# A change to a kernel

A Trainium2 kernel in raw Bass. Each change is traced through the code before it is run; then its result is given, and at the end why.

## The inputs

From the reference program:

~~~python
kernel_name = 'mk_audio_tower_d2_tok_audfeat768_r4_24239d'
~~~

The reference program's inputs, by name, type and shape:

~~~text
x: float32 [4, 64, 750]
L0_tok_w_t3: float32 [1, 4, 3]
L0_tok_b_t3: float32 [1]
L0_tok_w_c3: float32 [1, 4, 3]
L0_tok_b_c3: float32 [1]
L0_tok_w_t5: float32 [1, 4, 5]
L0_tok_b_t5: float32 [1]
L0_tok_w_c5: float32 [1, 4, 5]
L0_tok_b_c5: float32 [1]
L0_tok_w_t7: float32 [1, 4, 7]
L0_tok_b_t7: float32 [1]
L0_tok_w_c7: float32 [1, 4, 7]
L0_tok_b_c7: float32 [1]
L0_attn_Wq: float32 [192, 192]
L0_attn_Wk: float32 [192, 192]
L0_attn_Wv: float32 [192, 192]
L0_attn_Wo: float32 [192, 192]
L0_ffn_norm_w: float32 [192]
L0_ffn_router_w: float32 [8, 192]
L0_ffn_gate_w: float32 [8, 384, 192]
L0_ffn_up_w: float32 [8, 384, 192]
L0_ffn_down_w: float32 [8, 192, 384]
L1_attn_wq: float32 [192, 768]
L1_attn_wk: float32 [192, 768]
L1_attn_wv: float32 [192, 768]
L1_attn_wproj: float32 [768, 192]
L1_attn_bproj: float32 [192]
L1_attn_rk_v: float32 [30, 64]
L1_attn_rk_h: float32 [30, 64]
L1_attn_rv_v: float32 [30, 64]
L1_attn_rv_h: float32 [30, 64]
L1_ffn_Ws: float32 [192, 8]
L1_ffn_bs: float32 [8]
L1_ffn_W1: float32 [8, 192, 768]
L1_ffn_b1: float32 [8, 768]
L1_ffn_W2: float32 [8, 768, 192]
L1_ffn_b2: float32 [8, 192]
~~~

## The kernel

This version passes the check below. Parts that the changes do not touch are left out, as marked.

~~~python
import itertools
import numpy as np
import concourse.bass as bass
from concourse import mybir
from contextlib import ExitStack
F32 = mybir.dt.float32
F32R = mybir.dt.float32r
I32 = mybir.dt.int32
U32 = mybir.dt.uint32
ALU = mybir.AluOpType
ACT = mybir.ActivationFunctionType
AX = mybir.AxisListType
# ... lines 13 to 137 left out
        S = sb("S", [128, L])
# ... lines 139 to 658 left out
    name, top, S, turns, rest = cfg.name, cfg.top, cfg.tiles, cfg.turns, cfg.rest
# ... lines 660 to 1306 left out
                        v.tensor_tensor(y[:, j, :], psY[:, 0:E], b2[:, bass.ds(here, 1), :].rearrange(
                            "p o e -> p (o e)"), ALU.add).then_inc(s_b2, 1)
                        dve.wait_ge(s_b2, RING * i + (j + 1))
                        dve.wait_ge(s_hr, RING * i + (j + 1))
                        v.scalar_tensor_tensor(y[:, j, :], y[:, j, :], prob[:, bass.ds(RING * i + j, 1)],
                                               hres[:, j, :], ALU.mult, ALU.add).then_inc(s_y, 1)
                    if j < ahead:
                        hidden_columns(i, j + 1)
            if cfg.gated:
                for j in range(2):
                    rest_of_tokens(0, j)
            owner = None if cfg.gated else nc.vector.alloc_register(f"{name}_expert")
            if cfg.gated:
                gated_hidden(0, 0)
            else:
                dve.wait_ge(s_eid, 1)
                dve.wait_ge(s_prob, 1)
                link(v.tensor_copy(prob[:], psY[:, 256:256 + S]))
                for x in range(1, PARTS):
                    link(v.tensor_tensor(prob[:], prob[:], psY[:, 256 + x * S:256 + (x + 1) * S], ALU.add))
            hidden_columns(0, 0)
            with dve.Fori(0, turns) as i:
                turn(i, RING, RING)
            turn(turns, rest, rest - 1)
def moe_inputs(f):
    t = np.ascontiguousarray
    gu = np.concatenate([f["L0_ffn_gate_w"], f["L0_ffn_up_w"]], axis=1)
    def router(w):
        out = np.zeros((96, 2, 32), w.dtype)
        out[:, :, 0:NE] = w.reshape(2, 96, NE).transpose(1, 0, 2)
        return out
    return {
        "m0_wr": router(f["L0_ffn_router_w"].T),
        "m0_row": f["L0_ffn_norm_w"],
        "m0_w1": t(gu.transpose(2, 0, 1)),
        "m0_w2": t(f["L0_ffn_down_w"].transpose(2, 0, 1).reshape(3, 128, NE, E).transpose(1, 2, 0, 3)),
        "m1_wr": router(f["L1_ffn_Ws"]),
        "m1_row": f["L1_ffn_bs"],
        "m1_w1": t(f["L1_ffn_W1"].transpose(1, 0, 2)),
        "m1_b1": f["L1_ffn_b1"],
        "m1_w2": t(f["L1_ffn_W2"].reshape(NE, 6, 128, E).transpose(2, 0, 1, 3)),
        "m1_b2": t(f["L1_ffn_b2"].reshape(NE * E)),
# ... lines 1349 to 1355 stand in the diff
PART = (0, L - HP)
NPR = HG // 2
NVG = -(-(L - 1) // GRID)
SCALE = HD ** -0.5
RV, RH, ONE, DEN = 64, 96, 127, 95
CLS = 28 * 20 + 27
V_SETS = [(range(a, min(a + 6, NVG - 1)), GRID) for a in range(0, NVG - 1, 6)] \
    + [(range(NVG - 1, NVG), L - 1 - GRID * (NVG - 1))]
FULL = L - 1 - GRID * (NVG - 1)
H_SETS = [(range(a, min(a + 6, FULL)), NVG) for a in range(0, FULL, 6)] \
    + [(range(a, min(a + 6, GRID)), NVG - 1) for a in range(FULL, GRID, 6)]
NV, NHS = len(V_SETS), len(H_SETS)
NSET = 1 + NV + NHS
TABLE_SETS = (
    ("v", ((range(0, 6), GRID), (range(6, 12), GRID))),
    ("v", ((range(12, 18), GRID), (range(18, 24), GRID))),
    ("v", ((range(24, NVG - 1), GRID), (range(NVG - 1, NVG), FULL))),
    ("h", ((range(0, 6), NVG), (range(6, 12), NVG))),
    ("h", ((range(12, 16), NVG), (range(16, FULL), NVG))),
    ("h", ((range(FULL, 24), NVG - 1), (range(24, GRID), NVG - 1))),
)
NTS = len(TABLE_SETS) + 1
TERMS = ((0, 0), (1, 0), (0, 1), (2, 2), (3, 2))
HALF2 = HALF + 1
def relative_inputs(f):
    def rows(table, n, g):
        at = np.zeros(n, int) if g is None else np.clip(np.arange(n) - g, -REACH, REACH) + REACH + 1
        return table[at]
    out = {}
    for key, v, hh in (("rq", f["L1_attn_rk_v"], f["L1_attn_rk_h"]), ("rv", f["L1_attn_rv_v"], f["L1_attn_rv_h"])):
        for side, table, n, count in (("v", v, NVG, NVG), ("h", hh, GRID, GRID)):
            t = np.zeros((128, count + 1, 64), table.dtype)
            for g in range(count + 1):
                r = np.concatenate([rows(table, n, None if g == 0 else g - 1), table[0:1]])
                if key == "rq":
                    t[0:64, g, 0:n + 1] = r.T
                    t[64:128, g, 32:33 + n] = r.T
                else:
                    at = RV if side == "v" else RH
                    t[at:at + n + 1, g] = r
                    if side == "v":
                        t[0:64, g] = np.eye(64, dtype=table.dtype)
# ... lines 1398 to 1452 left out
def window_attention(nc, keep, A, h, ident, W4, room, share, Y0, s_back):
    ctx = ExitStack()
    with ctx:
# ... lines 1456 to 1519 left out
        def _(sp):
# ... lines 1521 to 1537 left out
            def turn(i, last_batch):
                wait = waiter(sp, i)
                for half in range(2):
# ... lines 1541 to 1560 left out
                    wait("row_scores", u0 * CH + AHEAD)
# ... lines 1562 to 1576 left out
                    elif not last_batch:
# ... lines 1578 to 1631 left out
            wait("table_product", half * NTS + m + 1)
            copy(work[RV:RV + NVG + 1, par::2, L - 1], t_banks[m % 4][32 * par:32 * par + NVG + 1, 0:NPR])
            copy(work[RH:RH + GRID + 1, par::2, L - 1], t_banks[m % 4][32 * par:32 * par + GRID + 1, NPR:2 * NPR]
                 ).then_inc(sg[done], 1)
        @block.tensor
        def _(pe):
            def turn_tokens(i, g):
                wait = waiter(pe, i)
                for c in (2 * g, 2 * g + 1):
                    wait("tokens_normal", c + 1)
                    at = c % 2 * P
                    nc.tensor.transpose(psM[:, g % 2, at:at + P], nb[:, c, 0:128], ident[0:P, 0:P])
                    last = nc.tensor.transpose(psM[0:64, g % 2, 2 * P + at:3 * P + at], nb[:, c, 128:E],
                                               ident[0:P, 0:P])
                last.then_inc(sg["tokens_turned"], 1)
            def project(weights, pr, a, shift, done):
                lo = a * (HALF - 1) + shift
                for x, (k, m) in enumerate(TERMS):
                    last = nc.tensor.matmul(psM[:, a, 0:HALF2], weights[:, k, pr * 128:pr * 128 + 128],
                                            hn[:, m, lo:lo + HALF2], start=(x == 0), stop=(x == len(TERMS) - 1))
                last.then_inc(sg[done], 1)
            def keys_part(i, half, n):
                wait = waiter(pe, i)
                if n == 0:
                    pe.wait_ge(s_wkv, 64 * i + 32 * half + 16)
                    wait("columns_ready", 3)
                elif n == 4 or n == 5:
                    wait("pairs_ready", half * 6 + n + 1)
                elif n >= 2:
                    wait("khi_ready", half * 6 + n - 1)
                    wait("klo_ready", half * 6 + n - 1)
                project(wkv, n // 2, n % 2, 0, "k_product")
            def queries_part(i, half, n):
                wait = waiter(pe, i)
                if n == 0:
                    pe.wait_ge(s_wq, 32 * i + 16 * (half + 1))
                if n < 2:
                    wait("khi_ready", half * 6 + n + 3)
                    wait("klo_ready", half * 6 + n + 3)
                else:
                    wait("pairs_ready", half * 6 + n - 1)
# ... lines 1673 to 1693 stand in the diff
                wait("out_dve", half * HG + HG)
                wait("out_act", half * HG + HG)
                for par in range(2):
                    nc.tensor.matmul(r_banks[0][64 * par:64 * par + 64, 0:NPR], rv[0:RH, 0, :],
                                     work[0:RH, par::2, L - 1], start=True, stop=False)
                for par in range(2):
                    last = nc.tensor.matmul(r_banks[0][64 * par:64 * par + 64, 0:NPR], rv[RH:128, 0, :],
                                            work[RH:128, par::2, CLS], start=False, stop=True)
                last.then_inc(sg["rel_product"], 1)
                for m, (gs, n) in enumerate(V_SETS):
                    if m == 3:
                        wait("rel_h_added", half * (NHS + 1) + 1)
                    if m > 3:
                        wait("rel_v_copied", half * NV + m - 3)
                    for a, g in enumerate(gs):
                        for par in range(2):
                            last = nc.tensor.matmul(
                                r_banks[(1 + m) % 4][64 * par:64 * par + 64, a * NPR * n:(a + 1) * NPR * n],
                                rv[0:RH, g + 1, :], group_tokens(work[0:RH, par::2, :], "v", g, n),
                                start=True, stop=True)
                    last.then_inc(sg["rel_product"], 1)
                for m, (gs, n) in enumerate(H_SETS):
                    if m < 4:
                        wait("rel_v_copied", half * NV + NV + m - 3)
                    else:
                        wait("rel_h_added", half * (NHS + 1) + m - 2)
                    for a, g in enumerate(gs):
                        for par in range(2):
                            last = nc.tensor.matmul(
                                r_banks[(1 + NV + m) % 4][64 * par:64 * par + 64, a * NPR * n:(a + 1) * NPR * n],
                                rv[RH:128, g + 1, :], group_tokens(work[RH:128, par::2, :], "h", g, n),
                                start=True, stop=True)
                    last.then_inc(sg["rel_product"], 1)
            def query_tables(i, half):
                wait = waiter(pe, i)
                wait("pairs_ready", half * 6 + 6)
                def bank_free(m):
                    if m == 2:
                        wait("khi_ready", half * 6 + 6)
                        wait("klo_ready", half * 6 + 6)
                    if m >= 4:
# ... lines 1735 to 1760 left out
            def boundary(old, new):
# ... lines 1762 to 1783 left out
                        pe.wait_ge(s_wp, 32 * i + 16 * (half + 1))
                        wait("out_divided", half * NPR + NPR)
                    if c >= 2:
                        wait("h_updated", half * CH + c - 1)
                    for pr in range(NPR):
                        last = nc.tensor.matmul(psO[0:P, c % 2, 0:E], outs[:, pr, c * P:(c + 1) * P],
                                                wp[:, pr, :], start=(pr == 0), stop=(pr == NPR - 1))
                    last.then_inc(sg["projected"], 1)
                def first_rows(x):
                    if new is None:
                        return
                    i, half = new
                    wait = waiter(pe, i)
                    u0 = half * HG
                    if x % CH == 0:
                        wait("qhi_ready", u0 + x // CH + 1)
                    if x == 0 and old is not None:
                        waiter(pe, old[0])("rel_h_added", (old[1] + 1) * (NHS + 1))
                    if x >= 2:
                        wait("max_ready", u0 * CH + x - 1)
                    if x == CH + 1:
                        wait("max_row", u0 + 1)
                    row_scores(wait, u0 + x // CH, x % CH, (psS[0], psM)[x % 2])
                    if x == CH:
                        max_to_row(wait, u0)
                token_values(0)
                token_values(1)
                project_out(0)
                project_out(1)
                first_rows(0)
                first_rows(1)
                token_values(2)
                project_out(2)
                first_rows(2)
                first_rows(3)
                token_values(3)
                project_out(3)
                first_rows(4)
                first_rows(5)
                first_rows(6)
                token_values(4)
                project_out(4)
# ... lines 1826 to 1833 stand in the diff
                def scores(u, c):
                    wd = u * CH + c
                    if c == 0:
                        wait("qlo_ready", u + 1)
                        pe.wait_ge(s_md[u % 2], i * (16 * 6) + 16 * (u // 2 + 1))
                    if wd >= u0 * CH + 2:
                        wait("exp_ready", wd - 1)
                    at = slice(c * P, (c + 1) * P)
                    q1, q2 = qhi[:, u % HG, :], qlo[:, u % HG % QLO, :]
                    for x, (kk, qq) in enumerate(((khi, q1), (khi, q2), (klo, q1))):
                        for a in range(2):
                            last = nc.tensor.matmul(psS[wd % 2][0:P, a, 0:HP], kk[:, u % HG, at],
                                                    qq[:, PART[a]:PART[a] + HP], start=(x == 0), stop=(x == 2))
                    last.then_inc(sg["scores_ready"], 1)
                def values(u, c):
                    wd = u * CH + c
                    wait("exp_ready", wd + 1)
                    if c == 0 and u > u0:
                        wait("out_dve", u)
                        wait("out_act", u)
                    at = [slice(a * HP, (a + 1) * HP) for a in range(2)]
                    for a in range(2):
                        nc.tensor.matmul(psO[:, a, 0:HP], vhi[:, c, u % HG, :], Phi[:, wd % 2, at[a]],
                                         start=(c == 0), stop=False)
                    for a in range(2):
                        nc.tensor.matmul(psO[0:HD, a, 0:HP], vlo[:, c, u % HG, :], Phi[:, wd % 2, at[a]],
                                         start=False, stop=False)
                    wait("exp_rest", wd + 1)
                    for a in range(2):
                        last = nc.tensor.matmul(psO[:, a, 0:HP], vhi[:, c, u % HG, :], Plo[:, wd % 2, at[a]],
                                                start=False, stop=(c == CH - 1))
                    last.then_inc(sg["values_added"], 1)
                wait("max_ready", u0 * CH + AHEAD - (1 - AHEAD % 2))
                scores(u0, 0)
                wait("vlo_ready", (half + 1) * CH)
                first = HG * CH - AHEAD
                for x in range(HG * CH):
                    if x > first:
                        fill(i, half, x, last_batch)
                    if x + 1 < HG * CH:
                        scores(*divmod(u0 * CH + x + 1, CH))
                    mu, mc = divmod(u0 * CH + x + AHEAD, CH)
                    if mu < u0 + HG:
                        if mc == 0:
                            wait("qhi_ready", mu + 1)
                            wait("max_row", mu)
                        wait("max_ready", mu * CH + mc)
                        row_scores(wait, mu, mc, psM)
                    elif x == first:
                        wait("max_row", u0 + HG)
                        fill(i, half, x, last_batch)
                    if x > 0:
                        values(*divmod(u0 * CH + x - 1, CH))
                    if mc == CH - 1 and mu < u0 + HG:
                        max_to_row(wait, mu)
# ... lines 1889 to 1894 stand in the diff
                query_tables(i, 1)
                boundary((i, 0), (i, 1))
                words(i, 1, last_batch)
                if last_batch:
# ... lines 1899 to 1904 stand in the diff
                    keys_part(i + 1, 0, 4)
                    keys_part(i + 1, 0, 5)
                    value_tables(i, 1)
                    query_tables(i + 1, 0)
                    boundary((i, 1), (i + 1, 0))
            turn_tokens(0, 0)
            turn_tokens(0, 1)
            waiter(pe, 0)("columns_ready", 1)
            turn_tokens(0, 2)
            for n in range(4):
                keys_part(0, 0, n)
            for n in range(6):
                queries_part(0, 0, n)
            keys_part(0, 0, 4)
            keys_part(0, 0, 5)
            pe.wait_ge(s_w, 16 * 3)
            pe.wait_ge(s_oz, 1)
            pe.wait_ge(s_og, 1)
            query_tables(0, 0)
            boundary(None, (0, 0))
            with pe.Fori(0, B - 1) as i:
                turn(i, False)
            turn(B - 1, True)
        @block.scalar
        def _(act):
            act.wait_ge(s_ln, 1)
            nc.scalar.activation(rstd[:, 0:CH], rstd[:, 0:CH], ACT.Sqrt).then_inc(s_sd, 1)
            act.wait_ge(s_oh, 32)
            for hh in range(HG):
                nc.scalar.activation(khi[64:128, hh, :], oh, ACT.Copy)
            def copy_tokens(i, g):
                wait = waiter(act, i)
                wait("tokens_turned", g + 1)
                at = slice(2 * g * P, 2 * (g + 1) * P)
                if g == 0:
                    nc.scalar.activation(hn[:, 0, L:L + 1], psM[:, 0, 0:1], ACT.Copy)
                    nc.scalar.activation(hn[0:64, 2, L:L + 1], psM[0:64, 0, 2 * P:2 * P + 1], ACT.Copy)
                nc.scalar.activation(hn[:, 0, at], psM[:, g % 2, 0:2 * P], ACT.Copy)
                nc.scalar.activation(hn[0:64, 2, at], psM[0:64, g % 2, 2 * P:4 * P], ACT.Copy
                                     ).then_inc(sg["columns_rounded"], 1)
            def keys_part(i, half, n):
                waiter(act, i)("k_product", half * 6 + n + 1)
                pr, a = n // 2, n % 2
                for par in range(2):
                    last = nc.scalar.activation(khi[0:64, 2 * pr + par, a * HALF:(a + 1) * HALF],
                                                psM[64 * par:64 * par + 64, a, a:a + HALF], ACT.Copy)
                last.then_inc(sg["khi_ready"], 1)
            def queries_part(i, half, n):
                waiter(act, i)("q_product", half * 6 + n + 1)
                pr, a = n // 2, n % 2
                nc.scalar.activation(pairs[:, pr, a * HALF:(a + 1) * HALF], psM[:, a, a:a + HALF], ACT.Copy
# ... lines 1956 to 1975 stand in the diff
                    wait("rel_product", half * NSET + m + 2)
                    k = len(gs)
                    nc.scalar.activation(
                        grid_rows(outs, 1, gs, n),
                        r_banks[(1 + m) % 4][:, 0:k * NPR * n].rearrange("p (g h n) -> p h g n", h=NPR, n=n),
                        ACT.Copy).then_inc(sg["rel_v_copied"], 1)
            def boundary(old, new):
                i, half = new
                wait = waiter(act, i)
                wait("pairs_ready", half * 6 + 6)
                for x in range(HG):
                    nc.scalar.activation(work[0:64, x, 0:L], pairs[64 * (x % 2):64 * (x % 2) + 64, x // 2, :], ACT.Copy
                                         ).then_inc(sg["work_ready"], 1)
                relative_rows(act, wait, half, 0, lambda o, x: nc.scalar.activation(o, x, ACT.Copy),
                              "table_rows_act")
                wait("table_rows_act", (half + 1) * NTS)
                wait("table_rows_dve", (half + 1) * NTS)
                wait("work_ready", half * HG + HG)
                if old is not None:
                    waiter(act, old[0])("out_divided", old[1] * NPR + NPR)
                for x in range(HG):
                    nc.scalar.activation(qhi[0:ONE, x, :], work[0:ONE, x, 0:L], ACT.Copy
                                         ).then_inc(sg["qhi_ready"], 1)
                    wait("v_product", half * CH + x + 1)
                    nc.scalar.activation(vhi[:, x, :, 0:64],
                                         psS[1][0:P, x % 2, 0:HG * HD].rearrange("p (h d) -> p h d", d=HD),
                                         ACT.Copy).then_inc(sg["vhi_ready"], 1)
            def words(i, half, last_batch):
                wait = waiter(act, i)
                u0 = half * HG
                def output(u):
                    wait("values_added", (u + 1) * CH)
                    rest = 2 * HP - L
                    if u < u0 + HG - 1:
                        nc.scalar.activation(work[:, u % HG, HP:L], psO[:, 1, rest:HP], ACT.Copy
                                             ).then_inc(sg["out_act"], 1)
                        return
                    rows = (L - 1 - HP) // GRID
                    end = rest + rows * GRID
                    by_column = work[RH:128, u % HG, 0:GRID * NVG].rearrange("p (b a) -> p b a", a=NVG)
                    nc.scalar.activation(work[0:RH, u % HG, HP:L], psO[0:RH, 1, rest:HP], ACT.Copy)
                    nc.scalar.activation(by_column[:, :, 14:GRID],
                                         psO[RH:128, 1, rest:end].rearrange("p (a b) -> p b a", b=GRID), ACT.Copy)
                    nc.scalar.activation(by_column[:, 0:FULL + 1, GRID], psO[RH:128, 1, end:HP], ACT.Copy
                                         ).then_inc(sg["out_act"], 1)
                def turn_sums(u, part):
                    by_column = turning[RH:128, :].rearrange("p (b a) -> p b a", a=NVG)
                    by_row = work[RH:128, u % HG, 0:GRID * GRID].rearrange("p (a b) -> p b a", b=GRID)
                    if part == 0:
                        wait("out_dve", u + 1)
                        wait("out_act", u + 1)
                        if u > u0:
                            wait("sums_back", half * (HG - 1) + u - u0)
                        nc.scalar.activation(by_column[:, 0:14, 0:GRID], by_row[:, 0:14, :], ACT.Copy)
                        return
                    nc.scalar.activation(by_column[:, 14:GRID, 0:GRID], by_row[:, 14:GRID, :], ACT.Copy)
                    nc.scalar.activation(by_column[:, 0:FULL + 1, GRID], work[RH:128, u % HG, GRID * GRID:L], ACT.Copy
                                         ).then_inc(sg["sums_turned"], 1)
                for x in range(HG * CH):
                    u, c = divmod(u0 * CH + x, CH)
                    wd = u * CH + c
                    if x > 0:
                        fill(i, half, x - 1, last_batch)
                    wait("scores_ready", wd + 1)
                    if wd >= u0 * CH + 2:
                        wait("values_added", wd - 1)
                    for to in (Phi, PT):
                        last = nc.scalar.activation(to[:, wd % 2, :].rearrange("p (a l) -> p a l", a=2),
                                                    psS[wd % 2][0:P, :, 0:HP], ACT.Exp, scale=SCALE)
                    last.then_inc(sg["exp_ready"], 1)
                    if c == 0 and u > u0:
                        output(u - 1)
                    if c in (2, 3) and u > u0:
                        turn_sums(u - 1, c - 2)
                fill(i, half, HG * CH - 1, last_batch)
# ... lines 2051 to 2056 stand in the diff
                boundary((i, 0), (i, 1))
                words(i, 1, last_batch)
# ... lines 2059 to 2064 stand in the diff
                    keys_part(i + 1, 0, 4)
                    keys_part(i + 1, 0, 5)
                    value_tables(i, 1)
                    boundary((i, 1), (i + 1, 0))
            copy_tokens(0, 0)
            copy_tokens(0, 1)
            copy_tokens(0, 2)
            for n in range(4):
                keys_part(0, 0, n)
            for n in range(6):
                queries_part(0, 0, n)
            keys_part(0, 0, 4)
            keys_part(0, 0, 5)
            act.wait_ge(s_ln, 2)
            nc.scalar.activation(rstd[:, CH:NT], rstd[:, CH:NT], ACT.Sqrt).then_inc(s_sd, 1)
            act.wait_ge(s_sum3, 3)
            for hh in range(HG):
                last = nc.scalar.activation(vhi[:, :, hh, 64:128], ohT, ACT.Copy)
            last.then_inc(s_og, 1)
            boundary(None, (0, 0))
            with act.Fori(0, B - 1) as i:
                turn(i, False)
            turn(B - 1, True)
        @block.vector
        def _(dve):
            v = nc.vector
            link = Chain(dve, s_v)
            def combine(b):
                dve.wait_ge(s_back[b], 64)
                for k in range(2):
                    for c in range(CH):
                        t = b * CH + c
                        last = v.scalar_tensor_tensor(h[:, t, :], room.got[b][k][:, c, :], share[:, k, t:t + 1],
                                                      h[:, t, :], ALU.mult, ALU.add)
                    if k == 0:
                        link(last)
                last.then_inc(s_sum if b == 0 else s_sum3, 1)
            def statistics(b0, b1):
                for t in range(b0 * CH, b1 * CH):
                    v.bn_stats(st[:, t, :], h[:, t, :]).then_inc(s_v, 1)
                link.n += (b1 - b0) * CH
                dve.wait_ge(s_v, link.n)
                for t in range(b0 * CH, b1 * CH):
                    v.bn_aggr(mv_[:, t, :], st[:, t, :]).then_inc(s_v, 1)
                link.n += (b1 - b0) * CH
                dve.wait_ge(s_v, link.n)
                mine = slice(b0 * CH, b1 * CH)
                v.tensor_scalar(rstd[:, mine], mv_[:, mine, 1], EPS, None, ALU.add).then_inc(s_ln, 1)
            def roots(b0, b1, n):
                dve.wait_ge(s_sd, n)
                link(v.reciprocal(rstd[:, b0 * CH:b1 * CH], rstd[:, b0 * CH:b1 * CH]))
            combine(0)
            dve.wait_ge(s_sum, 1)
            statistics(0, 1)
            roots(0, 1, 1)
            dve.wait_ge(s_bpw, 16)
            def normalise(i, c):
                t = i * CH + c
                v.tensor_scalar(nb[:, c, :], h[:, bass.ds(t, 1), :].rearrange("p o e -> p (o e)"),
                                mean[:, bass.ds(t, 1)], rstd[:, bass.ds(t, 1)], ALU.subtract,
                                ALU.mult).then_inc(sg["tokens_normal"], 1)
            def split_tokens(i, g):
                waiter(dve, i)("columns_rounded", g + 1)
                at = slice(2 * g * P, 2 * (g + 1) * P)
                if g == 0:
                    v.tensor_tensor(hn[:, 1, L:L + 1], psM[:, 0, 0:1], hn[:, 0, L:L + 1].bitcast(F32), ALU.subtract)
                    v.tensor_tensor(hn[64:128, 2, L:L + 1], psM[0:64, 0, 2 * P:2 * P + 1],
                                    hn[0:64, 2, L:L + 1].bitcast(F32), ALU.subtract)
                v.tensor_tensor(hn[:, 1, at], psM[:, g % 2, 0:2 * P], hn[:, 0, at].bitcast(F32), ALU.subtract)
                v.tensor_tensor(hn[64:128, 2, at], psM[0:64, g % 2, 2 * P:4 * P], hn[0:64, 2, at].bitcast(F32),
                                ALU.subtract).then_inc(sg["columns_ready"], 1)
            def add_bias(i):
                waiter(dve, i)("tokens_normal", CH)
                hb = h[:, bass.ds(i * CH, CH), :]
                v.tensor_tensor(hb, hb, bp[:].unsqueeze(1).broadcast_to([P, CH, E]), ALU.add).then_inc(s_bp, 1)
            def keys_part(i, half, n):
                waiter(dve, i)("khi_ready", half * 6 + n + 1)
                pr, a = n // 2, n % 2
                for par in range(2):
                    to = slice(a * HALF, (a + 1) * HALF)
                    last = v.tensor_tensor(klo[0:64, 2 * pr + par, to], psM[64 * par:64 * par + 64, a, a:a + HALF],
                                           khi[0:64, 2 * pr + par, to].bitcast(F32), ALU.subtract)
# ... lines 2147 to 2162 stand in the diff
                v.reciprocal(two, two).then_inc(sg["inverse_ready"], 1)
            def value_tables(i, half):
                wait = waiter(dve, i)
                wait("rel_product", half * NSET + 1)
                v.tensor_copy(outs[:, :, 0], r_banks[0][:, 0:NPR]).then_inc(sg["rel_h_added"], 1)
                wait("rel_v_copied", (half + 1) * NV)
                for m, (gs, n) in enumerate(H_SETS):
                    wait("rel_product", half * NSET + 1 + NV + m + 1)
                    k = len(gs)
                    dst = grid_columns(outs, 1, gs, n)
                    v.tensor_tensor(dst, dst, r_banks[(1 + NV + m) % 4][:, 0:k * NPR * n].rearrange(
                        "p (g h n) -> p h n g", h=NPR, n=n), ALU.add).then_inc(sg["rel_h_added"], 1)
                wait("rel_h_added", (half + 1) * (NHS + 1))
                dve.wait_ge(s_db, (2 * i + half + 1) * (32 * NPR))
                for pr in range(NPR):
                    v.tensor_tensor(outs[:, pr, 0:L], outs[:, pr, 0:L], rdb[:, pr, :], ALU.mult
                                    ).then_inc(sg["out_divided"], 1)
            def maxima(i, u, c, bank):
                wait = waiter(dve, i)
                wait("row_scores", u * CH + c + 1)
                v.tensor_reduce(nmx[:, u % 2, c:c + 1], bank[0:P, :, 0:376], AX.XY, ALU.max,
                                negate=True).then_inc(sg["max_ready"], 1)
            def to_row(i, u):
                waiter(dve, i)("max_turned", u + 1)
                v.tensor_copy(mrow[:, u % 2, :], psM[0:CH, 0, 384:384 + P]).then_inc(sg["max_row"], 1)
            def boundary(old, new):
                def values_rest(c):
                    if new is None:
                        return
                    i, half = new
                    waiter(dve, i)("vhi_ready", half * CH + c + 1)
                    v.tensor_tensor(vlo[:, c, :, :],
                                    psS[1][0:P, c % 2, 0:HG * HD].rearrange("p (h d) -> p h d", d=HD),
                                    vhi[:, c, :, 0:64].bitcast(F32), ALU.subtract).then_inc(sg["vlo_ready"], 1)
                def first_maxima(x):
                    if new is None:
                        return
                    i, half = new
                    maxima(i, half * HG + x // CH, x % CH, (psS[0], psM)[x % 2])
                def first_row():
                    if new is None:
                        return
                    to_row(new[0], new[1] * HG)
                def update(c):
                    if old is None:
                        return
                    i, half = old
                    wait = waiter(dve, i)
                    if c == 0:
                        dve.wait_ge(s_bp, i + 1)
                    wait("projected", half * CH + c + 1)
                    if half == 1:
                        wait("h_updated", c + 1)
                    hc = h[:, bass.ds(i * CH + c, 1), :].rearrange("p o e -> p (o e)")
                    v.tensor_tensor(hc, hc, psO[0:P, c % 2, 0:E], ALU.add).then_inc(sg["h_updated"], 1)
                if new is not None:
                    relative_rows(dve, waiter(dve, new[0]), new[1], 1, lambda o, x: v.tensor_copy(o, x),
                                  "table_rows_dve")
                update(0)
                values_rest(0)
                first_maxima(0)
                first_maxima(1)
                values_rest(1)
                update(1)
                first_maxima(2)
                first_maxima(3)
                values_rest(2)
                update(2)
                first_maxima(4)
                first_maxima(5)
                values_rest(3)
                first_row()
                first_maxima(6)
                update(3)
# ... lines 2237 to 2244 stand in the diff
                    waiter(dve, old[0])("h_updated", (old[1] + 1) * CH)
            def words(i, half, last_batch):
                wait = waiter(dve, i)
                u0 = half * HG
                def output(u):
                    wait("values_added", (u + 1) * CH)
                    if u < u0 + HG - 1:
                        v.tensor_copy(work[:, u % HG, 0:HP], psO[:, 0, 0:HP]).then_inc(sg["out_dve"], 1)
                        return
                    v.tensor_copy(work[0:RH, u % HG, 0:HP], psO[0:RH, 0, 0:HP])
                    v.tensor_copy(work[RH:128, u % HG, 0:GRID * NVG].rearrange("p (b a) -> p b a", a=NVG)[:, :, 0:14],
                                  psO[RH:128, 0, 0:HP].rearrange("p (a b) -> p b a", b=GRID)
                                  ).then_inc(sg["out_dve"], 1)
                def sums_back(u):
                    wait("sums_turned", half * (HG - 1) + u - u0 + 1)
                    v.tensor_copy(work[RH:128, u % HG, 0:GRID * NVG], turning[RH:128, :]).then_inc(sg["sums_back"], 1)
                for x in range(HG * CH):
                    u, c = divmod(u0 * CH + x, CH)
                    wd = u * CH + c
                    mu, mc = divmod(wd + AHEAD, CH)
                    if mu < u0 + HG:
                        if mc == 0:
                            dve.wait_ge(s_md[mu % 2], i * (16 * 6) + 16 * (mu // 2))
                        maxima(i, mu, mc, psM)
                    if x > 0:
                        fill(i, half, x - 1, last_batch)
                    wait("exp_ready", wd + 1)
                    v.tensor_tensor(Plo[:, wd % 2, :], PT[:, wd % 2, :], Phi[:, wd % 2, :].bitcast(F32),
                                    ALU.subtract).then_inc(sg["exp_rest"], 1)
                    if c == 0 and u > u0:
                        output(u - 1)
                    if c == 4 and u > u0:
                        sums_back(u - 1)
                    if c == 5 and u > u0 and u % 2 == 0:
                        inverse(i, half, u % HG // 2 - 1)
                    if mc == CH - 1 and mu < u0 + HG:
                        to_row(i, mu)
                    if half == 1 and not last_batch:
                        if 16 <= x < 16 + CH:
                            normalise(i + 1, x - 16)
                fill(i, half, HG * CH - 1, last_batch)
                output(u0 + HG - 1)
            def turn(i, last_batch):
                words(i, 0, last_batch)
                keys_part(i, 1, 4)
                inverse(i, 0, NPR - 1)
                keys_part(i, 1, 5)
# ... lines 2292 to 2298 left out
                else:
                    add_bias(i + 1)
                    inverse(i, 1, NPR - 1)
                    keys_part(i + 1, 0, 4)
                    keys_part(i + 1, 0, 5)
# ... lines 2304 to 2311 left out
            for n in range(4):
                keys_part(0, 0, n)
            combine(2)
            combine(3)
            keys_part(0, 0, 4)
            keys_part(0, 0, 5)
# ... lines 2318 to 2378 left out
~~~

## The check

Each version is built for the chip and then run in the instruction-level simulator with its race detector on. The run must end, and the outputs must be finite and agree with the reference within bounds. A version can fail by a data race, a semaphore race, a deadlock, NaN or inf, wrong values, a read of memory that it has not written, or a refusal by the build. The simulator fills memory that was never written with NaN and refuses most reads of bytes that still belong to an earlier tile.

## Change 1, to the kernel above

~~~diff
--- before.py
+++ after.py
@@ -1349,7 +1349,7 @@
     }
 NH, HD, GRID, REACH = 12, 64, 27, 14
 HG = 6
-AHEAD = 10
+AHEAD = 8
 QLO = 2
 LW = 1 + 28 * GRID
 HP = 14 * GRID
@@ -1673,21 +1673,21 @@
                 project(wq, n // 2, n % 2, 1, "q_product")
             def fill(i, half, x, last_batch):
                 if half == 0:
-                    if 26 <= x < 30:
-                        keys_part(i, 1, x - 26)
-                    elif x >= 30:
-                        queries_part(i, 1, x - 30)
+                    if 28 <= x < 32:
+                        keys_part(i, 1, x - 28)
+                    elif x >= 32:
+                        queries_part(i, 1, x - 32)
                 elif not last_batch:
-                    if x == 26:
+                    if x == 28:
                         turn_tokens(i + 1, 0)
                         turn_tokens(i + 1, 1)
-                    elif x == 27:
+                    elif x == 29:
                         waiter(pe, i + 1)("columns_ready", 1)
                         turn_tokens(i + 1, 2)
-                    elif 29 <= x < 33:
-                        keys_part(i + 1, 0, x - 29)
-                    elif x >= 33:
-                        queries_part(i + 1, 0, x - 33)
+                    elif 31 <= x < 35:
+                        keys_part(i + 1, 0, x - 31)
+                    elif x >= 35:
+                        queries_part(i + 1, 0, x - 35)
             def value_tables(i, half):
                 wait = waiter(pe, i)
                 wait("exp_ready", half * 36 + 36)
@@ -1826,8 +1826,6 @@
                 first_rows(7)
                 token_values(5)
                 project_out(5)
-                first_rows(8)
-                first_rows(9)
             def words(i, half, last_batch):
                 wait = waiter(pe, i)
                 u0 = half * HG
@@ -1889,6 +1887,8 @@
                 values(u0 + HG - 1, CH - 1)
             def turn(i, last_batch):
                 words(i, 0, last_batch)
+                queries_part(i, 1, 4)
+                queries_part(i, 1, 5)
                 keys_part(i, 1, 4)
                 keys_part(i, 1, 5)
                 value_tables(i, 0)
@@ -1899,6 +1899,8 @@
                     value_tables(i, 1)
                     boundary((i, 1), None)
                 else:
+                    queries_part(i + 1, 0, 1)
+                    queries_part(i + 1, 0, 2)
                     queries_part(i + 1, 0, 3)
                     queries_part(i + 1, 0, 4)
                     queries_part(i + 1, 0, 5)
@@ -1956,20 +1958,20 @@
                                      ).then_inc(sg["pairs_ready"], 1)
             def fill(i, half, x, last_batch):
                 if half == 0:
-                    if 26 <= x < 30:
-                        keys_part(i, 1, x - 26)
-                    elif x >= 30:
-                        queries_part(i, 1, x - 30)
+                    if 28 <= x < 32:
+                        keys_part(i, 1, x - 28)
+                    elif x >= 32:
+                        queries_part(i, 1, x - 32)
                 elif not last_batch:
-                    if x == 26:
+                    if x == 28:
                         copy_tokens(i + 1, 0)
                         copy_tokens(i + 1, 1)
-                    elif x == 27:
+                    elif x == 29:
                         copy_tokens(i + 1, 2)
-                    elif 29 <= x < 33:
-                        keys_part(i + 1, 0, x - 29)
-                    elif x >= 33:
-                        queries_part(i + 1, 0, x - 33)
+                    elif 31 <= x < 35:
+                        keys_part(i + 1, 0, x - 31)
+                    elif x >= 35:
+                        queries_part(i + 1, 0, x - 35)
             def value_tables(i, half):
                 wait = waiter(act, i)
                 for m, (gs, n) in enumerate(V_SETS):
@@ -2051,6 +2053,8 @@
                 output(u0 + HG - 1)
             def turn(i, last_batch):
                 words(i, 0, last_batch)
+                queries_part(i, 1, 4)
+                queries_part(i, 1, 5)
                 keys_part(i, 1, 4)
                 keys_part(i, 1, 5)
                 value_tables(i, 0)
@@ -2059,6 +2063,8 @@
                 if last_batch:
                     value_tables(i, 1)
                 else:
+                    queries_part(i + 1, 0, 1)
+                    queries_part(i + 1, 0, 2)
                     queries_part(i + 1, 0, 3)
                     queries_part(i + 1, 0, 4)
                     queries_part(i + 1, 0, 5)
@@ -2147,16 +2153,16 @@
                 last.then_inc(sg["klo_ready"], 1)
             def fill(i, half, x, last_batch):
                 if half == 0:
-                    if 26 <= x < 30:
-                        keys_part(i, 1, x - 26)
+                    if 28 <= x < 32:
+                        keys_part(i, 1, x - 28)
                 elif not last_batch:
-                    if x == 26:
+                    if x == 28:
                         split_tokens(i + 1, 0)
                         split_tokens(i + 1, 1)
-                    elif x == 27:
+                    elif x == 29:
                         split_tokens(i + 1, 2)
-                    elif 29 <= x < 33:
-                        keys_part(i + 1, 0, x - 29)
+                    elif 31 <= x < 35:
+                        keys_part(i + 1, 0, x - 31)
             def inverse(i, half, pr):
                 two = dcol[:, 2 * pr:2 * pr + 2, :]
                 dve.wait_ge(s_dc, (2 * i + half) * (16 * NPR) + 16 * (pr + 1))
@@ -2237,8 +2243,6 @@
                 first_maxima(7)
                 values_rest(4)
                 update(4)
-                first_maxima(8)
-                first_maxima(9)
                 values_rest(5)
                 update(5)
                 if old is not None:
~~~

### Trace

1. The diff, hunk by hunk:
 - `AHEAD = 10` becomes 8. It feeds the sync queue's `wait("row_scores", u0 * CH + AHEAD)`, the tensor engine's `words`, and the vector engine's `maxima`.
 - Tensor `fill`: keys, tokens and queries start two trips later (psM, wkv, wq, hn).
 - Tensor `boundary`: `first_rows(8)` and `first_rows(9)` are removed (psS[0], psM, `row_scores`).
 - Tensor `turn`: queries 4, 5 of half 1 and queries 1, 2 of the next batch move behind `words`.
 - Scalar `fill` and `turn`: the same shifts (khi, pairs, hn).
 - Vector `fill`: keys and `split_tokens` move two trips later.
 - Vector `boundary`: `first_maxima(8)` and `first_maxima(9)` are removed (`max_ready`).

2. Do the row-score counts still meet? The boundary now issues x = 0..7, which is 8 increments. At `words` x = 0, `divmod(u0*CH + 8, 6)` gives mu = u0+1, mc = 2, and the wait is `max_ready` >= 6*u0 + 8, which `first_maxima(7)` supplies. At x = 27, mu = u0+5 and mc = 5, the 36th row. At x = 28, `first = 36 - 8 = 28`, so the `elif` arm runs. No word is skipped or repeated on the tensor or vector engine.

3. Is psS[0] free for `scores(u0, 0)`? The wait becomes 8 - (1 - 0) = 7, so maxima 0..6 are done. The last even row, x = 6, is the last boundary row in psS[0]. psS[1] is written by word 1 only after `wait("vlo_ready", (half + 1) * CH)`. Closed by these two waits.

4. Is psO still protected against `update(5)`? `values(u0, 0)` is issued at x = 1, after `max_ready` >= 6*u0 + 9. Row 8's maximum is now the vector engine's `words` x = 0, which follows `update(5)` and the `h_updated` wait that ends `boundary`. The first overwrite of psO is therefore ordered.

5. Is the maximum row in time? For u0+1 it is turned at x = 3. The vector engine's x = 3 `to_row` needs `exp_ready` 4 and `max_turned`. Word 3's scores were issued at tensor x = 2, and exponential 3 needs `values_added` 2, issued at x = 2. At tensor x = 4, `wait("max_row", mu)` can therefore be met, and `scores(u0+1, 0)` follows at x = 5 with its `s_md` wait. For the vector engine at mu = u0+2, s_md[0] >= 16 asks only for head 0's transfer. No cycle appears in the printed waits.

6. Do the fills line up, half 0? Keys 0..3 run at x = 28..31 and queries 0..3 at 32..35, then 4, 5, then keys 4, 5. Query 0 waits for `khi_ready` 9 and `klo_ready` 9. Key 2 is issued at x = 30 and handled by the scalar and vector engines at their x = 31, before they wait for word 31. Query 3 at x = 35 needs `pairs_ready` 8, the scalar engine's `fill(33)` at x = 34. Keys 4 waits `pairs_ready` 11, that is query 4. The scalar `turn` issues queries 4, 5 before keys 4 as well.

7. Half 1: tokens are turned at 28 and 29, keys at 31..34, query 0 at 35, and queries 1..5 afterwards, once each. At tensor x = 29 `columns_ready` 1 comes from vector `fill(28)` at its x = 29, which needs scalar `fill(28)`. That needs exponential 28, whose scores were issued at x = 27 and whose `values_added` 27 was issued at x = 27. `normalise` at 16..21 is earlier. khi heads 0..3 are rewritten only when word 29 or later is being scored, so old heads 0..3 are past. These close.

8. What does the moved `row_scores` threshold still imply? The sync queue waits once per half for 6*u0 + AHEAD, then runs branches that include `elif not last_batch:`, the place for the next half's or batch's transfers. Before, count 10 was raised by `first_rows(9)`, and the tensor order was `token_values(5)`, `project_out(5)`, `first_rows(8)`, `first_rows(9)`. The Trainium skill's TensorE page states that matmuls start and complete in program order, so count 10 also implied that the boundary's value products and projections had finished reading.

9. Now count 8 is raised by `first_rows(7)`, and the order is `first_rows(7)`, `token_values(5)`, `project_out(5)`. The threshold is thus met with two readers still to come. `project_out(5)` reads `wp` and `outs`; `token_values(5)` produces the last `v_product`. For half 0 of batch 0 the wait is 8 and for half 1 it is 44, and both lie before those calls. No later increment stands between the wait and the transfers on the printed lines.

10. Which buffer is then refilled? The bodies of `token_values` and of the sync branches are left out. The printed counts give evidence: keys wait `64 * i + 32 * half + 16`, so each half brings two transfers on `s_wkv`, and keys need only the first. That fits key weights followed by value weights in the one buffer `wkv`, with `token_values` reading the second. The next half's key weights must then wait until all six value products are done. The old threshold gave that; the new one does not cover chunk 5. An unseen `v_product` wait in the same queue would close it, and cannot be excluded.

11. Could something else hold the transfer back? The tensor engine has still to run its sixth value product when the count arrives, and the sync queue's printed wait does not name `v_product` or `projected`. The DMA page of the skill leaves ordering to completion semaphores, so a refill of a weight buffer released by `row_scores` 8 would be unordered with `token_values(5)`. The detector would report that without any value having to change.

12. Weighing: counts, banks and fills close, so a deadlock or a PSUM conflict is not expected. The riskiest place is the sync queue's release at `u0 * CH + AHEAD`, which has moved in front of `token_values(5)` and `project_out(5)`. The forecast is a data race between a weight refill and those last matmul reads. It is uncertain because the refill lines are not printed, and a pass remains possible if another wait guards them.

Verdict before the run: it fails with a data race (chance of passing: 42 in 100).

### Result

The version passed the check. It also gave the right result on a Trainium2 chip.

## Why change 1 passed

A near version failed with a data race:

~~~text
PsumBankConflict: PSUM bank conflict (core 0): PE WRITE(a1_S0) and the earlier DVE READ(a1_S0) both use PSUM bank 0, partitions 0-31, and nothing orders them: the earlier instruction is DVE instruction #783 and engine PE is only synchronized with DVE instructions through #781.
Prior Instruction I-9657 : DVE TensorReduce wait:S[a1_row_scores]>=9 out=[dt.float32@a1_nmx_set+8:[[12, 125], [1, 1]]] in=[dt.float32@a1_S0_set:[[1024, 125], [512, 2], [1, 376]]] op=AluOpType.max axis=AxisListType.XY negate=True  update:S[a1_max_ready]++1
[cut]
~~~

From that version to this one:

~~~diff
--- before.py
+++ after.py
@@ -1827,6 +1827,4 @@
                 token_values(5)
                 project_out(5)
-                first_rows(8)
-                first_rows(9)
             def words(i, half, last_batch):
                 wait = waiter(pe, i)
@@ -2246,6 +2244,4 @@
                 values_rest(4)
                 update(4)
-                first_maxima(8)
-                first_maxima(9)
                 values_rest(5)
                 update(5)
~~~

The easiest place to break is the hand-over of `psS[0]` from boundary row scores to word scores. Even rows use `psS[0]` and odd rows `psM`, by `(psS[0], psM)[x % 2]`. In `words`, `wait("max_ready", u0 * CH + AHEAD - (1 - AHEAD % 2))` stands before `scores(u0, 0)`. With `AHEAD` 8 the threshold is 7 past `u0 * CH`, so maxima 0 to 6 are done. With boundary rows 0 to 7, row 6 is the last in `psS[0]`, so the wait covers it. Row 7, in `psM`, is covered by `max_ready` 8 at x = 0.

The near version kept `first_rows(8)`, `first_rows(9)` and their maxima. Row 8 then goes to `psS[0]` and its maximum reads it. The message shows that read: DVE #783, waiting for `a1_row_scores` >= 9. PE is synchronized only through #781, likely `first_maxima(7)`, which `first_rows(9)` waits for. The PE write is likely `scores(u0, 0)`: its threshold of 7 leaves row 8's maximum unordered.

The deciding rule, in the message, is that PE and DVE accesses to one PSUM bank and partition range must be ordered. The Trainium skill's PSUM page says the hardware does not arbitrate. Removing the two calls on each queue restores the cover.

The trace in hindsight. The orders and counts in steps 8 and 9 are right: count 8 does arrive before `token_values(5)` and `project_out(5)`. Steps 10 to 12 went wrong in what they drew from that. Step 11 held that "a refill of a weight buffer released by `row_scores` 8 would be unordered with `token_values(5)`". It assumed, without a printed transfer, that the wait releases that refill and that nothing else holds it. Step 10 got there from the count `64 * i + 32 * half + 16`, which fixes when keys may start and says nothing of what starts the next transfer. The printed wait shows a lower threshold, and no printed line ties it to a `wkv` refill. A lost implication is only a question until both accesses are named. The passing run reported no such race.

Steps 3 and 4 were sound. Step 3 had computed the threshold 7 and the last even row 6, the pair that decides this case, and should have carried more weight. The counts in steps 5 to 7 stand on recount.

To carry over. When a look-ahead constant changes with its boundary calls, check that the first word's wait covers the last boundary row in the shared PSUM bank. Do not turn a lower wait threshold into a race until both accesses are named.
